# A change to a kernel

A Trainium2 kernel in Tile for eight cores. Each change is traced through the code before it is run; then its result is given, and at the end why.

## The inputs

From the reference program:

~~~python
kernel_name = 'mk_perceiver_d1_seqx_r4_9c2898'
~~~

The reference program's inputs, by name, type and shape, before any split over the cores:

~~~text
x: bfloat16 [16, 64, 1024]
ctx_4096: bfloat16 [16, 1024, 1024]
L0_xattn_x1_scale: bfloat16 [1]
L0_xattn_x1_zp: bfloat16 [1]
L0_xattn_x2_scale: bfloat16 [1]
L0_xattn_x2_zp: bfloat16 [1]
L0_attn_Wqkv: bfloat16 [1024, 1088]
L0_attn_Wo: bfloat16 [1024, 1024]
L0_ffn_weight: bfloat16 [1024, 1024]
L0_ffn_bias: bfloat16 [1024]
L0_ffn_gate_w: bfloat16 [8, 1024]
L0_ffn_in_channel_scale: bfloat16 [8, 1024]
L0_ffn_out_channel_scale: bfloat16 [8, 1024]
~~~

## The kernel

This version passes the check below.

~~~python
import numpy as np
import ml_dtypes
import concourse.tile as tile
from concourse import mybir
from concourse.libnrt import PhysicalAddress, get_dma_mask_from_physical, logical_to_physical_core_id
F32 = mybir.dt.float32
BF = mybir.dt.bfloat16
HF = mybir.dt.float16
ALU = mybir.AluOpType
ACT = mybir.ActivationFunctionType
AX = mybir.AxisListType
ENG = mybir.EngineType
NEG = -1e30
EPS = 1e-5
MAGIC = 1024.0
def input_shard_spec():
    ax = ("core_a", "core_b", "hbm")
    return {"x": (ax, None, None), "ctx_4096": (ax, None, None), "L0_ffn_weight": (ax, None)}
def _consts():
    bf = ml_dtypes.bfloat16
    r = np.arange(64)
    mB = np.where(r[None, :] > r[:, None], NEG, 0.0)
    slopes = 2.0 ** (-0.25 * (np.arange(32) + 1.0))
    def pad(m):
        o = np.zeros((128, m.shape[1]))
        o[:m.shape[0]] = m
        return o
    dd = np.concatenate([np.eye(64), np.eye(64)], axis=1)
    bl = np.concatenate([dd, np.ones((3, 128))])
    tl = np.concatenate([dd, np.tile(np.tile(r, 2)[None, :], (3, 1))])
    main = np.concatenate([np.eye(128), pad(mB), pad(mB.T), pad(bl), pad(tl)], axis=1).astype(bf)
    def split3(v):
        v = v.astype(np.float64)
        hi = v.astype(bf)
        r1 = v - hi.astype(np.float64)
        lo = r1.astype(bf)
        return np.stack([hi, lo, (r1 - lo.astype(np.float64)).astype(bf)])
    order = [hb * 4 + j for j in range(4) for hb in range(8)]
    sB = split3((slopes[order][:, None] * r[None, :]).reshape(-1))
    sT = split3(np.repeat(slopes[order], 64))
    rows = np.concatenate([sB, sT], axis=1).astype(bf)
    return main, rows
def kernel(tc, ins, outs):
    nc = tc.nc
    V, S, G, T = nc.vector, nc.scalar, nc.gpsimd, nc.tensor
    out = outs[0]
    x_d, ctx_d = ins["x"], ins["ctx_4096"]
    wqkv_d, wo_d = ins["L0_attn_Wqkv"], ins["L0_attn_Wo"]
    w_d, bias_d, gw_d = ins["L0_ffn_weight"], ins["L0_ffn_bias"], ins["L0_ffn_gate_w"]
    ics_d, ocs_d = ins["L0_ffn_in_channel_scale"], ins["L0_ffn_out_channel_scale"]
    main_np, rows_np = _consts()
    main_d = nc.inline_tensor(main_np, name="k_main")
    rows_d = nc.inline_tensor(rows_np, name="k_rows")
    with tc.tile_pool(name="sb", bufs=1) as sb, \
         tc.tile_pool(name="ps", bufs=1, space=tile.bass.MemoryType.PSUM) as ps:
        def bank(i, shape, dt=F32):
            return ps.tile(shape, dt, tag=f"bank{i}", name=f"bank{i}")
        def st(shape, dt, name):
            return sb.tile(shape, dt, name=name)
        S.preload_act_table_set("natural_log_exp_and_others")
        def load(q, o, i):
            return q.dma_start(out=o, in_=i)
        x_sb = st([128, 1024], BF, "x_sb")
        sc = st([128, 4], BF, "sc")
        main = st([128, 512], BF, "main")
        wsh = st([128, 1024], BF, "wsh")
        wqkv = st([128, 8, 1088], BF, "wqkv")
        wo = st([128, 8, 1024], BF, "wo")
        bias = st([128, 1024], BF, "bias")
        NCH, CW = 4, 256
        ctx = [st([128, 2, 8, CW], BF, f"ctx{c}") for c in range(NCH)]
        snames = ["L0_xattn_x1_scale", "L0_xattn_x1_zp", "L0_xattn_x2_scale", "L0_xattn_x2_zp"]
        pieces = [(c, k0, b) for c in range(NCH) for k0 in (0, 4) for b in range(2)]
        def load_piece(c, k0, b):
            load(nc.sync, ctx[c][:, b, k0:k0 + 4],
                 ctx_d[b, k0 * 128:(k0 + 4) * 128, c * CW:(c + 1) * CW].rearrange("(kt p) n -> p kt n", p=128))
        load(nc.sync, x_sb[:], x_d[:, :, :].rearrange("b s d -> (b s) d"))
        load(nc.gpsimd, sc[:, 1:2], ins[snames[1]][:].partition_broadcast(128))
        for i in (2, 3, 0):
            load(nc.scalar, sc[:, i:i + 1], ins[snames[i]][:].partition_broadcast(128))
        for p in pieces:
            load_piece(*p)
        for i in range(2):
            load(nc.sync, wqkv[:, 2 * i:2 * i + 2], wqkv_d[i * 256:(i + 1) * 256, :].rearrange("(kt p) n -> p kt n", p=128))
        load(nc.sync, wsh[:], w_d[:, :])
        woS = st([128, 1024], BF, "woS")
        pid = nc.sync.partition_id()
        load(nc.sync, woS[:], wo_d[:, :].rearrange("(g blk d) n -> blk g d n", g=4, blk=8)[tile.bass.ds(pid, 1)].rearrange("a g d n -> (a g) d n"))
        for i in range(2, 4):
            load(nc.sync, wqkv[:, 2 * i:2 * i + 2], wqkv_d[i * 256:(i + 1) * 256, :].rearrange("(kt p) n -> p kt n", p=128))
        wo_v = wo_d[:, :].rearrange("(g blk d) n -> g d blk n", g=4, blk=8)
        for g in range(4):
            load(nc.sync, wo[g * 32:(g + 1) * 32], wo_v[g])
        load(nc.sync, bias[:], bias_d[:].partition_broadcast(128))
        cB = st([67, 32, 64], BF, "cB")
        cT = st([67, 32, 64], BF, "cT")
        load(nc.gpsimd, main[:, 0:128], main_d[:, 0:128])
        load(nc.gpsimd, main[:, 128:512], main_d[:, 128:512])
        load(nc.gpsimd, cB[64:67].rearrange("p a b -> p (a b)"), rows_d[:, 0:2048])
        load(nc.gpsimd, cT[64:67].rearrange("p a b -> p (a b)"), rows_d[:, 2048:4096])
        gw = st([8, 1024], BF, "gw")
        load(nc.gpsimd, gw[:], gw_d[:, :])
        ics = st([8, 1024], BF, "ics")
        load(nc.gpsimd, ics[:], ics_d[:, :])
        ocs = st([8, 1024], BF, "ocs")
        load(nc.gpsimd, ocs[:], ocs_d[:, :])
        ident = main[:, 0:128]
        blh = main[0:67, 256:384]
        tlh = main[0:67, 384:512]
        epst = st([128, 1], F32, "epst")
        vz = st([128, 2, 33], BF, "vz")
        scf = st([128, 4], F32, "scf")
        s1, z1, s2, z2 = (scf[:, i:i + 1] for i in range(4))
        der = st([128, 8], F32, "der")
        inv1, inv2, zm1, zm2, s12, nsz = (der[:, i:i + 1] for i in range(6))
        bn1 = st([128, 2, 6], F32, "bn1")
        bn2 = st([128, 4, 6], F32, "bn2")
        mv1 = st([128, 2], F32, "mv1")
        mv2 = st([128, 2], F32, "mv2")
        lr1 = st([128, 2], F32, "lr1")
        lr2 = st([128, 2], F32, "lr2")
        ab = st([128, 2], F32, "ab")
        qa = st([128, 1024], HF, "qa")
        q1c = st([128, 1024], HF, "q1c")
        rs = st([128, 2], F32, "rs")
        identh = st([128, 128], HF, "identh")
        q1T = st([128, 8, 128], HF, "q1T")
        xb = st([128, 1024], F32, "xb")
        x1 = st([128, 1024], F32, "x1")
        gwT = st([128, 8, 8], BF, "gwT")
        wmine = st([128, 1024], BF, "wmine")
        wall = st([128, 8, 1024], BF, "wall")
        wbmine = st([128, 16], BF, "wbmine")
        wball = st([128, 8, 16], BF, "wball")
        every = st([128, 8, 1024], BF, "every")
        mine = st([128, 1024], BF, "mine")
        xn = st([128, 1024], BF, "xn2")
        xT = st([128, 8, 128], BF, "xT2")
        nmr = st([128, 1], F32, "nmr")
        wk4 = st([128, 8, 4, 32], BF, "wk4")
        qT = st([128, 8, 128], BF, "qT")
        kT = st([128, 128], BF, "kT")
        nm = st([128, 32], BF, "nm")
        mxS = st([128, 128], BF, "mxS")
        PT = st([128, 4, 8, 64], BF, "PT")
        rd = st([128, 4, 8], F32, "rd")
        av = st([128, 4, 8, 32], BF, "av")
        aT = st([128, 8, 128], BF, "aT")
        wbf = st([128, 1], F32, "wbf")
        x1m = st([128, 1024], BF, "x1m")
        onesb = st([128, 1], BF, "onesb")
        def rstd(lr, var, **kw):
            S.activation(lr[:, 0:1], var, ACT.Ln, bias=epst[:], **kw)
            S.activation(lr[:, 1:2], lr[:, 0:1], ACT.Exp, scale=-0.5)
            return lr[:, 1:2]
        def piece_ap(i):
            c, k0, b = pieces[i]
            raw = ctx[c][:, b, k0:k0 + 4]
            return raw, raw.bitcast(HF)
        def qscale(i, eng):
            raw, qf = piece_ap(i)
            if eng is not S:
                eng.tensor_scalar(qf, raw, inv2, zm2, ALU.mult, ALU.add)
            else:
                S.activation(qf, raw, ACT.Identity, bias=zm2, scale=inv2)
        def qclip(i):
            _, qf = piece_ap(i)
            V.tensor_scalar(qf, qf, MAGIC, MAGIC + 255.0, ALU.max, ALU.min)
        def filler(n, o):
            for _ in range(n):
                T.matmul(o, lhsT=ident, rhs=main[:, 0:256], start=True, stop=True, skip_group_check=True)
        def s1_mm(c, k0):
            for kt in range(k0, k0 + 4):
                for b in range(2):
                    T.matmul(acc[c][b * 64:(b + 1) * 64], lhsT=q1T[:, kt, b * 64:(b + 1) * 64], rhs=ctx[c][:, b, kt].bitcast(HF),
                             start=kt == 0, stop=kt == 7)
        def evac1(c):
            sl = slice(c * CW, (c + 1) * CW)
            V.scalar_tensor_tensor(x1[:, sl], acc[c][:], s12, xb[:, sl], ALU.mult, ALU.add)
            V.bn_stats(bn2[:, c], x1[:, sl])
        with tc.manual_schedule(engines={ENG.PE, ENG.Activation, ENG.DVE}), \
             tc.collective(replica_groups=[list(range(8))], shared_outs=[wball[:], wall[:], every[:]], sems=6) as cc:
            with tc.manual_schedule(engines={ENG.Pool}):
                V.memset(epst[:], EPS)
                G.memset(onesb[:], 1.0)
                V.memset(vz[:], 0.0)
                V.memset(vz[0:64, 0, 32:33], 1.0)
                V.memset(vz[64:128, 1, 32:33], 1.0)
                for i in range(2):
                    V.bn_stats(bn1[:, i], x_sb[:, i * 512:(i + 1) * 512])
                V.bn_aggr(mv1[:], bn1[:])
                m1, r1 = mv1[:, 0:1], rstd(lr1, mv1[:, 1:2])
                V.tensor_copy(scf[:, 2:4], sc[:, 2:4])
                V.reciprocal(inv2, s2)
                V.tensor_scalar(zm2, z2, MAGIC, None, ALU.add)
                qscale(0, V)
                qscale(1, S)
                V.tensor_copy(scf[:, 0:2], sc[:, 0:2])
                V.reciprocal(inv1, s1)
                V.tensor_scalar(zm1, z1, MAGIC, None, ALU.add)
                qclip(0)
                V.tensor_tensor(ab[:, 0:1], r1, inv1, ALU.mult)
                V.tensor_tensor(s12, s1, s2, ALU.mult)
                V.scalar_tensor_tensor(ab[:, 1:2], ab[:, 0:1], m1, zm1, ALU.mult, ALU.subtract)
                V.scalar_tensor_tensor(nsz, s12, -1.0, zm2, ALU.mult, ALU.mult)
                V.tensor_scalar(qa[:], x_sb[:], ab[:, 0:1], ab[:, 1:2], ALU.mult, ALU.subtract)
                qscale(2, S)
                qscale(3, G)
                V.tensor_copy(identh[:], ident)
                V.tensor_scalar(qa[:], qa[:], MAGIC, MAGIC + 255.0, ALU.max, ALU.min)
                qclip(1)
                V.tensor_scalar(q1c[:], qa[:], zm1, None, ALU.subtract)
                qt = bank(4, [128, 8, 128], HF)
                for kt in range(8):
                    T.transpose(qt[:, kt], q1c[:, kt * 128:(kt + 1) * 128], identh[:])
                qscale(4, V)
                qclip(2)
                qscale(5, S)
                qclip(4)
                S.copy(q1T[:, 0:4], qt[:, 0:4])
                V.tensor_copy(q1T[:, 4:8], qt[:, 4:8])
                ones = st([128, 1], HF, "ones")
                G.memset(ones[:], 1.0)
                rsp = bank(5, [128, 1])
                fb = bank(7, [128, 256])
                acc = [bank(c, [128, CW]) for c in range(NCH)]
                qclip(3)
                qscale(7, G)
                qscale(6, S)
                s1_mm(0, 0)
                for kt in range(8):
                    T.matmul(rsp[:], lhsT=q1T[:, kt], rhs=ones[:], start=kt == 0, stop=kt == 7)
                qscale(8, V)
                qclip(5)
                V.tensor_tensor(rs[:, 1:2], rsp[:], nsz, ALU.mult)
                onef = st([128, 1], F32, "onef")
                V.memset(onef[:], 1.0)
                for c in range(4):
                    sl = slice(c * 256, c * 256 + 256)
                    G.tensor_scalar(xb[:, sl], x_sb[:, sl], onef[:], rs[:, 1:2], ALU.mult, ALU.add)
                s1_mm(0, 4)
                filler(2, fb[:])
                qscale(9, S)
                qclip(8)
                qclip(6)
                qclip(7)
                s1_mm(1, 0)
                filler(2, fb[:])
                qscale(10, S)
                qclip(9)
                evac1(0)
                s1_mm(1, 4)
                filler(2, fb[:])
                qscale(11, G)
                qscale(12, S)
                qscale(13, S)
                qclip(10)
                evac1(1)
                s1_mm(2, 0)
                filler(2, fb[:])
                qclip(12)
                qclip(11)
                s1_mm(2, 4)
                filler(2, fb[:])
                qscale(14, V)
                qclip(13)
                qclip(14)
                s1_mm(3, 0)
                qscale(15, V)
                qclip(15)
                filler(1, fb[:])
                s1_mm(3, 4)
                evac1(2)
                evac1(3)
                G.tensor_copy(cB[0:64], main[0:64, 128:192].unsqueeze(1).to_broadcast([64, 32, 64]))
                G.tensor_copy(cT[0:64], main[0:64, 192:256].unsqueeze(1).to_broadcast([64, 32, 64]))
            sB = []
            for j in range(4):
                s = bank(4 + j, [128, 8, 64])
                T.matmul(s[:], lhsT=blh, rhs=cB[:, j * 8:(j + 1) * 8], start=True, stop=False, skip_group_check=True)
                sB.append(s)
            kv = bank(1, [128, 512])
            V.bn_aggr(mv2[:], bn2[:])
            m2, r2 = mv2[:, 0:1], rstd(lr2, mv2[:, 1:2])
            V.scalar_tensor_tensor(nmr[:], m2, -1.0, r2, ALU.mult, ALU.mult)
            V.tensor_scalar(xn[:, 0:512], x1[:, 0:512], m2, r2, ALU.subtract, ALU.mult)
            S.activation(xn[:, 512:768], x1[:, 512:768], ACT.Identity, bias=nmr[:], scale=r2)
            V.tensor_scalar(xn[:, 768:1024], x1[:, 768:1024], m2, r2, ALU.subtract, ALU.mult)
            tpa = bank(0, [128, 8, 128], BF)
            fk = kv[:, 192:448]
            filler(2, fk)
            tpw = bank(2, [128, 8, 128], BF)
            for ht in range(8):
                T.transpose(tpw[:, ht], wsh[:, ht * 128:(ht + 1) * 128], ident)
            tpg = bank(3, [128, 8, 8], BF)
            for kt in range(8):
                T.transpose(tpg[:, kt], gw[:, kt * 128:(kt + 1) * 128], ident[0:8, 0:8])
            filler(4, fk)
            for kt in range(8):
                T.transpose(tpa[:, kt], xn[:, kt * 128:(kt + 1) * 128], ident)
                if kt == 3:
                    filler(1, fk)
            S.copy(gwT[:], tpg[:])
            S.activation(wmine[:, 0:1024], tpw[:].rearrange("p a b -> p (a b)"), ACT.Sign)
            V.tensor_copy(xT[:, 0:4], tpa[:, 0:4])
            V.tensor_copy(xT[:, 4:8], tpa[:, 4:8])
            filler(3, fk)
            S.activation(woS[:], woS[:], ACT.Identity, scale=-1.0 / 1024.0, accum_out=wbf[:])
            S.activation(wbmine[:], wbf[:].to_broadcast([128, 16]), ACT.Copy)
            inc = cc.remote_dma_broadcast_einops(
                wball[:], wbmine[:],
                remote_sem=cc.sems[0], repeat="R p f -> S p R f")
            cc.wait_inc(cc.sems[0], inc, acquire=[wball[:]])
            inc = cc.remote_dma_broadcast_einops(
                wall[:], wmine[:],
                remote_sem=cc.sems[5], repeat="R p f -> S p R f")
            cc.wait_inc(cc.sems[5], inc, acquire=[wall[:]])
            for i in range(4):
                wk_ins = G.tensor_copy(wk4[:, 2 * i:2 * i + 2], wqkv[:, 2 * i:2 * i + 2, 1024:1056].unsqueeze(2).to_broadcast([128, 2, 4, 32]))
            qp = [bank(2, [128, 4, 128]), bank(3, [128, 4, 128])]
            for kt in range(8):
                f, l = kt == 0, kt == 7
                T.matmul(kv[:, 0:128], lhsT=wk4[:, kt].rearrange("p a b -> p (a b)"), rhs=xT[:, kt], start=f, stop=l, skip_group_check=True)
                for m in (4, 5, 6, 7, 0, 1, 2, 3):
                    T.matmul(qp[m // 4][:, m % 4], lhsT=wqkv[:, kt, m * 128:(m + 1) * 128], rhs=xT[:, kt],
                             start=f and m % 4 == 0, stop=l, skip_group_check=True)
                T.matmul(kv[:, 128:160], lhsT=xT[:, kt], rhs=wqkv[:, kt, 1056:1088], start=False, stop=l, skip_group_check=True)
            S.activation(kT[:], kv[:, 0:128], ACT.Copy, scale=32.0 ** -0.5)
            S.copy(qT[:, 4:8], qp[1][:])
            V.tensor_copy(qT[:, 0:4], qp[0][:])
            for b in range(2):
                bp = slice(b * 64, (b + 1) * 64)
                S.copy(vz[bp, b, 0:32], kv[bp, 128:160])
            sT = [bank(j, [128, 8, 64]) for j in range(4)]
            def sT_const(j):
                T.matmul(sT[j][:], lhsT=tlh, rhs=cT[:, j * 8:(j + 1) * 8], start=True, stop=False, skip_group_check=True)
            filler(5, sT[0][:, 0:4])
            sT_const(0)
            for hb in range(8):
                for j in range(4):
                    for b in range(2):
                        jp, bq = slice(32 * j, 32 * j + 32), slice(64 * b, 64 * b + 64)
                        T.matmul(sB[j][bq, hb], lhsT=qT[jp, hb, bq], rhs=kT[jp, bq], start=False, stop=hb == 7,
                                 skip_group_check=True, tile_position=(32 * j, 64 * b))
            for j in range(1, 4):
                sT_const(j)
            def sT_qk(j):
                for b in range(2):
                    jp, bq = slice(32 * j, 32 * j + 32), slice(64 * b, 64 * b + 64)
                    T.matmul(sT[j][bq], lhsT=kT[jp, bq], rhs=qT[jp, :, bq], start=False, stop=False,
                             skip_group_check=True, tile_position=(32 * j, 64 * b))
            mp, pv = [None] * 4, [None] * 4
            def vmax(j):
                V.tensor_reduce(nm[:, j * 8:(j + 1) * 8], sB[j][:], AX.X, ALU.max, negate=True)
            def mx_T(j):
                mp[j] = bank(4 + j, [128, 128], BF)
                T.transpose(mp[j][32 * j:32 * j + 8, :], nm[:, j * 8:(j + 1) * 8], ident)
            def mx_copy(j, eng):
                p8 = slice(32 * j, 32 * j + 8)
                (S.copy if eng is S else V.tensor_copy)(mxS[p8, :], mp[j][p8, :])
            def sel(j):
                p8 = slice(32 * j, 32 * j + 8)
                for hb in range(8):
                    for b in range(2):
                        bq = slice(64 * b, 64 * b + 64)
                        T.matmul(sT[j][bq, hb], lhsT=ident[p8, 32 * j + hb:32 * j + hb + 1].to_broadcast([8, 64]), rhs=mxS[p8, bq],
                                 start=False, stop=hb == 7, skip_group_check=True, tile_position=(32 * j, 64 * b))
            def exp(j):
                S.activation(PT[:, j], sT[j][:], ACT.Exp)
            def PV(j):
                pv[j] = bank(4 + j, [128, 8, 33]) if j else pv4[:, 0:264].rearrange("p (a b) -> p a b", b=33)
                for hb in range(8):
                    for b in range(2):
                        T.matmul(pv[j][b * 64:(b + 1) * 64, hb], lhsT=PT[:, j, hb], rhs=vz[:, b], start=True, stop=True, skip_group_check=True)
            def norm(j):
                V.reciprocal(rd[:, j], pv[j][:, :, 32])
                V.tensor_tensor(av[:, j].rearrange("p (h g) d -> p g h d", h=2),
                                pv[j][:, :, 0:32].rearrange("p (g h) d -> p g h d", h=2),
                                rd[:, j].rearrange("p (g h) -> p g h", h=2).unsqueeze(3).to_broadcast([128, 4, 2, 32]), ALU.mult)
            def a_T(j):
                for half in range(2):
                    T.transpose(tpx[:, 4 * half + j], av[:, j, half * 4:half * 4 + 4].rearrange("p a b -> p (a b)"), ident)
            def a_copy(j, eng):
                (S.copy if eng is S else V.tensor_copy)(aT[:, j:j + 5:4], tpx[:, j:j + 5:4])
            opb = [None] * 4
            def Wo(c, j):
                if j == 0:
                    opb[c] = bank(c, [128, 2, 128])
                for blk in (j, j + 4):
                    for i in range(2):
                        T.matmul(opb[c][:, i], lhsT=wo[:, blk, (2 * c + i) * 128:(2 * c + i + 1) * 128], rhs=aT[:, blk],
                                 start=blk == 0 and i == 0, stop=False, skip_group_check=True)
            def mean(j):
                for blk in (j, j + 4):
                    T.matmul(mo[:], lhsT=aT[:, blk], rhs=wball[:, blk, 0:1], start=blk == 0, stop=blk == 7)
            def x1_T(c):
                for i in range(2):
                    T.matmul(opb[c][:, i], lhsT=x1m[:, (2 * c + i) * 128:(2 * c + i + 1) * 128], rhs=ident,
                             start=False, stop=True, skip_group_check=True)
            vmax(0)
            vmax(1)
            mx_T(0)
            mx_copy(0, S)
            for j in range(4):
                sT_qk(j)
            vmax(2)
            vmax(3)
            mx_T(1)
            mx_copy(1, S)
            sel(0)
            exp(0)
            pv4 = bank(4, [128, 512])
            def pf(n):
                for _ in range(n):
                    T.matmul(pv4[:], lhsT=ident, rhs=main[:], start=True, stop=True, skip_group_check=True)
            mx_T(2)
            mx_copy(2, V)
            sel(1)
            exp(1)
            pf(1)
            mx_T(3)
            mx_copy(3, V)
            PV(0)
            norm(0)
            sel(2)
            exp(2)
            sel(3)
            exp(3)
            PV(1)
            norm(1)
            tpx = bank(4, [128, 8, 128], BF)
            a_T(0)
            a_copy(0, S)
            PV(2)
            norm(2)
            Wo(0, 0)
            Wo(1, 0)
            PV(3)
            norm(3)
            a_T(1)
            a_copy(1, S)
            Wo(2, 0)
            Wo(3, 0)
            a_T(2)
            a_copy(2, S)
            for c in range(4):
                Wo(c, 1)
            a_T(3)
            a_copy(3, S)
            for c in range(4):
                Wo(c, 2)
            mo = bank(5, [128, 1])
            cm = st([128, 1], F32, "cm")
            for j in range(4):
                mean(j)
            V.tensor_tensor(cm[:], mo[:], m2, ALU.subtract)
            for c in range(4):
                sl = slice(c * 256, c * 256 + 256)
                V.tensor_scalar(x1m[:, sl], x1[:, sl], cm[:], None, ALU.add)
            x3T = st([128, 8, 128], BF, "x3T")
            sqT = st([128, 8, 128], BF, "sqT")
            Wo(0, 3)
            Wo(1, 3)
            Wo(2, 3)
            x1_T(0)
            x1_T(1)
            Wo(3, 3)
            x1_T(2)
            x1_T(3)
            lg = bank(6, [128, 8])
            ss = bank(7, [128, 1])
            def logit(c):
                for kt in (2 * c, 2 * c + 1):
                    T.matmul(lg[:], lhsT=x3T[:, kt], rhs=gwT[:, kt], start=kt == 0, stop=kt == 7)
            def sumsq(c):
                for kt in (2 * c, 2 * c + 1):
                    T.matmul(ss[:], lhsT=sqT[:, kt], rhs=onesb[:, 0:1], start=kt == 0, stop=kt == 3)
            for c in range(4):
                k2 = slice(2 * c, 2 * c + 2)
                if c % 2 == 0:
                    V.tensor_copy(x3T[:, k2], opb[c][:])
                else:
                    S.copy(x3T[:, k2], opb[c][:])
            for c in range(4):
                k2 = slice(2 * c, 2 * c + 2)
                if c % 2 == 0:
                    V.tensor_tensor(sqT[:, k2], x3T[:, k2], x3T[:, k2], ALU.mult)
                elif c == 1:
                    G.tensor_tensor(sqT[:, k2], x3T[:, k2], x3T[:, k2], ALU.mult)
                else:
                    S.activation(sqT[:, k2], x3T[:, k2], ACT.Square)
            x2t = bank(5, [128, 8, 128], BF)
            ff = bank(4, [128, 256])
            logit(0)
            logit(1)
            filler(2, ff[:])
            logit(2)
            logit(3)
            filler(1, ff[:])
            sumsq(0)
            sumsq(2)
            filler(1, ff[:])
            sumsq(3)
            sumsq(1)
            for kt in range(8):
                T.transpose(x2t[:, kt], x3T[:, kt], ident)
            lr3 = st([128, 2], F32, "lr3")
            r3 = rstd(lr3, ss[:], scale=1.0 / 1024.0)
            nmx = st([128, 2], F32, "nmx")
            V.tensor_reduce(nmx[:, 0:1], lg[:], AX.X, ALU.max, negate=True)
            lgs = st([128, 8], F32, "lgs")
            V.tensor_scalar(lgs[:], lg[:], nmx[:, 0:1], None, ALU.add)
            E_ = st([128, 8], BF, "E_")
            filler(3, ff[:])
            Z = st([128, 4], F32, "Z")
            S.activation(E_[:], lgs[:], ACT.Exp, scale=r3, accum_out=Z[:, 0:1])
            x2b = st([128, 1024], F32, "x2b")
            def resid(half):
                sl = slice(half * 512, half * 512 + 512)
                V.scalar_tensor_tensor(x2b[:, sl], x2t[:, half * 4:half * 4 + 4].rearrange("p a b -> p (a b)"), cm[:], bias[:, sl],
                                       ALU.subtract, ALU.add)
            resid(0)
            rp = bank(3, [8, 128], BF)
            T.transpose(rp[:], E_[:], ident)
            filler(2, ff[:])
            ET = st([8, 128], BF, "ET")
            V.tensor_copy(ET[:], rp[:])
            V.reciprocal(Z[:, 1:2], Z[:, 0:1])
            G.tensor_scalar(Z[:, 3:4], r3, Z[:, 1:2], Z[:, 1:2], ALU.mult, ALU.mult)
            xsT = st([128, 8, 128], BF, "xsT")
            isp = [bank(0, [128, 4, 128]), bank(1, [128, 4, 128])]
            for half in range(2):
                for k4 in range(4):
                    kt = half * 4 + k4
                    T.matmul(isp[half][:, k4], lhsT=ics[:, kt * 128:(kt + 1) * 128], rhs=ET[:], start=True, stop=True)
                for q in range(2):
                    V.tensor_tensor(xsT[:, half * 4 + 2 * q:half * 4 + 2 * q + 2], isp[half][:, 2 * q:2 * q + 2],
                                    x3T[:, half * 4 + 2 * q:half * 4 + 2 * q + 2], ALU.mult)
            resid(1)
            osc = st([128, 1024], F32, "osc")
            def oscale(half):
                sl = slice(half * 512, half * 512 + 512)
                osp = bank(2 if half == 0 else 3, [128, 512])
                T.matmul(osp[:], lhsT=ET[:], rhs=ocs[:, sl], start=True, stop=True)
                S.activation(osc[:, sl], osp[:], ACT.Copy, scale=Z[:, 3:4])
            tmp = st([128, 1024], F32, "tmp")
            for c in range(4):
                sl = slice(c * 256, c * 256 + 256)
                y = bank((6, 7, 0, 1)[c], [128, 2, 128])
                for kt in range(8):
                    if c == 0 and kt in (0, 2):
                        oscale(kt // 2)
                    T.matmul(y[:], lhsT=xsT[:, kt], rhs=wall[:, 2 * c:2 * c + 2, kt * 128:(kt + 1) * 128], start=kt == 0, stop=kt == 7)
                V.tensor_tensor(tmp[:, sl], y[:].rearrange("p a b -> p (a b)"), osc[:, sl], ALU.mult)
                V.tensor_tensor(mine[:, sl], tmp[:, sl], x2b[:, sl], ALU.add)
            outv = out[:, :, :].rearrange("(r b) s d -> (b s) r d", r=8)
            for arm in tc.SwitchCoreId([ENG.Pool, ENG.SP], n=128):
                rank = arm.logical % 8
                root = PhysicalAddress.from_phys(
                    logical_to_physical_core_id(arm.logical - rank, arm.node_id_4), node_id=arm.node_id_4)
                if rank == 0:
                    cc.wait_entry_barrier(synchronizes=[every[:]])
                    for c in range(4):
                        sl = slice(c * 256, c * 256 + 256)
                        mask = 0
                        tot = 0
                        for r in range(1, 8):
                            ph = logical_to_physical_core_id(arm.logical + r, arm.node_id_4)
                            tot += bin(get_dma_mask_from_physical(ph, int(arm) % 128)).count("1")
                        nc.sync.dma_start(out=outv[:, 0, sl], in_=mine[:, sl])
                        cc.wait_inc(cc.sems[1 + c], tot, acquire=[every[:, :, sl]])
                        nc.sync.dma_start(out=outv[:, 1:8, sl], in_=every[:, 1:8, sl])
                else:
                    m = get_dma_mask_from_physical(int(arm) % 128, root.phys)
                    for c in range(4):
                        sl = slice(c * 256, c * 256 + 256)
                        cc.remote_dma(every[:, rank, sl], mine[:, sl], remote_sem=cc.sems[1 + c],
                                      pid=root.pnc, routing_id=root.rid, dma_engine_mask=m)
~~~

## The check

Each version is built for the chip and then run in the instruction-level simulator with its race detector on. The run must end, and the outputs must be finite and agree with the reference within bounds. A version can fail by a data race, a semaphore race, a deadlock, NaN or inf, wrong values, a read of memory that it has not written, or a refusal by the build. The simulator fills memory that was never written with NaN and refuses most reads of bytes that still belong to an earlier tile. Tile gives a tile its slot at its first write; tiles of one tag take their slots in the order in which the code first writes them, while other ready work may be reordered; a deadlock over slots is found when the kernel is built.

## Change 1, to the kernel above

~~~diff
--- before.py
+++ after.py
@@ -28,7 +28,8 @@
     dd = np.concatenate([np.eye(64), np.eye(64)], axis=1)
     bl = np.concatenate([dd, np.ones((3, 128))])
     tl = np.concatenate([dd, np.tile(np.tile(r, 2)[None, :], (3, 1))])
-    main = np.concatenate([np.eye(128), pad(mB), pad(mB.T), pad(bl), pad(tl)], axis=1).astype(bf)
+    bones = np.kron(np.eye(2), np.ones((64, 64)))
+    main = np.concatenate([np.eye(128), pad(mB), pad(mB.T), pad(bl), pad(tl), bones, dd.T], axis=1).astype(bf)
     def split3(v):
         v = v.astype(np.float64)
         hi = v.astype(bf)
@@ -62,7 +63,7 @@
             return q.dma_start(out=o, in_=i)
         x_sb = st([128, 1024], BF, "x_sb")
         sc = st([128, 4], BF, "sc")
-        main = st([128, 512], BF, "main")
+        main = st([128, 704], BF, "main")
         wsh = st([128, 1024], BF, "wsh")
         wqkv = st([128, 8, 1088], BF, "wqkv")
         wo = st([128, 8, 1024], BF, "wo")
@@ -95,7 +96,7 @@
         cB = st([67, 32, 64], BF, "cB")
         cT = st([67, 32, 64], BF, "cT")
         load(nc.gpsimd, main[:, 0:128], main_d[:, 0:128])
-        load(nc.gpsimd, main[:, 128:512], main_d[:, 128:512])
+        load(nc.gpsimd, main[:, 128:704], main_d[:, 128:704])
         load(nc.gpsimd, cB[64:67].rearrange("p a b -> p (a b)"), rows_d[:, 0:2048])
         load(nc.gpsimd, cT[64:67].rearrange("p a b -> p (a b)"), rows_d[:, 2048:4096])
         gw = st([8, 1024], BF, "gw")
@@ -107,6 +108,8 @@
         ident = main[:, 0:128]
         blh = main[0:67, 256:384]
         tlh = main[0:67, 384:512]
+        bones = main[:, 512:640]
+        dd = main[:, 640:704]
         epst = st([128, 1], F32, "epst")
         vz = st([128, 2, 33], BF, "vz")
         scf = st([128, 4], F32, "scf")
@@ -141,7 +144,7 @@
         qT = st([128, 8, 128], BF, "qT")
         kT = st([128, 128], BF, "kT")
         nm = st([128, 32], BF, "nm")
-        mxS = st([128, 128], BF, "mxS")
+        dg = st([128, 4, 8, 64], BF, "dg")
         PT = st([128, 4, 8, 64], BF, "PT")
         rd = st([128, 4, 8], F32, "rd")
         av = st([128, 4, 8, 32], BF, "av")
@@ -349,22 +352,14 @@
                     jp, bq = slice(32 * j, 32 * j + 32), slice(64 * b, 64 * b + 64)
                     T.matmul(sT[j][bq], lhsT=kT[jp, bq], rhs=qT[jp, :, bq], start=False, stop=False,
                              skip_group_check=True, tile_position=(32 * j, 64 * b))
-            mp, pv = [None] * 4, [None] * 4
+            pv = [None] * 4
             def vmax(j):
                 V.tensor_reduce(nm[:, j * 8:(j + 1) * 8], sB[j][:], AX.X, ALU.max, negate=True)
-            def mx_T(j):
-                mp[j] = bank(4 + j, [128, 128], BF)
-                T.transpose(mp[j][32 * j:32 * j + 8, :], nm[:, j * 8:(j + 1) * 8], ident)
-            def mx_copy(j, eng):
-                p8 = slice(32 * j, 32 * j + 8)
-                (S.copy if eng is S else V.tensor_copy)(mxS[p8, :], mp[j][p8, :])
-            def sel(j):
-                p8 = slice(32 * j, 32 * j + 8)
-                for hb in range(8):
-                    for b in range(2):
-                        bq = slice(64 * b, 64 * b + 64)
-                        T.matmul(sT[j][bq, hb], lhsT=ident[p8, 32 * j + hb:32 * j + hb + 1].to_broadcast([8, 64]), rhs=mxS[p8, bq],
-                                 start=False, stop=hb == 7, skip_group_check=True, tile_position=(32 * j, 64 * b))
+            def diag(j):
+                V.tensor_tensor(dg[:, j], dd.unsqueeze(1).to_broadcast([128, 8, 64]),
+                                nm[:, j * 8:(j + 1) * 8].unsqueeze(2).to_broadcast([128, 8, 64]), ALU.mult)
+            def sub_max(j):
+                T.matmul(sT[j][:], lhsT=bones, rhs=dg[:, j], start=False, stop=True, skip_group_check=True)
             def exp(j):
                 S.activation(PT[:, j], sT[j][:], ACT.Exp)
             def PV(j):
@@ -382,10 +377,7 @@
                     T.transpose(tpx[:, 4 * half + j], av[:, j, half * 4:half * 4 + 4].rearrange("p a b -> p (a b)"), ident)
             def a_copy(j, eng):
                 (S.copy if eng is S else V.tensor_copy)(aT[:, j:j + 5:4], tpx[:, j:j + 5:4])
-            opb = [None] * 4
             def Wo(c, j):
-                if j == 0:
-                    opb[c] = bank(c, [128, 2, 128])
                 for blk in (j, j + 4):
                     for i in range(2):
                         T.matmul(opb[c][:, i], lhsT=wo[:, blk, (2 * c + i) * 128:(2 * c + i + 1) * 128], rhs=aT[:, blk],
@@ -397,46 +389,34 @@
                 for i in range(2):
                     T.matmul(opb[c][:, i], lhsT=x1m[:, (2 * c + i) * 128:(2 * c + i + 1) * 128], rhs=ident,
                              start=False, stop=True, skip_group_check=True)
-            vmax(0)
-            vmax(1)
-            mx_T(0)
-            mx_copy(0, S)
             for j in range(4):
-                sT_qk(j)
-            vmax(2)
-            vmax(3)
-            mx_T(1)
-            mx_copy(1, S)
-            sel(0)
-            exp(0)
-            pv4 = bank(4, [128, 512])
-            def pf(n):
-                for _ in range(n):
-                    T.matmul(pv4[:], lhsT=ident, rhs=main[:], start=True, stop=True, skip_group_check=True)
-            mx_T(2)
-            mx_copy(2, V)
-            sel(1)
-            exp(1)
-            pf(1)
-            mx_T(3)
-            mx_copy(3, V)
-            PV(0)
+                vmax(j)
+                diag(j)
+                if j == 0:
+                    for i in range(4):
+                        sT_qk(i)
+                    pv4 = bank(4, [128, 512])
+                    def pf(n):
+                        for _ in range(n):
+                            T.matmul(pv4[:, 264:512], lhsT=ident, rhs=main[:, 0:248], start=True, stop=True, skip_group_check=True)
+                pf(2)
+                sub_max(j)
+                exp(j)
+                if j in (1, 2):
+                    PV(j - 1)
             norm(0)
-            sel(2)
-            exp(2)
-            sel(3)
-            exp(3)
-            PV(1)
+            PV(2)
             norm(1)
-            tpx = bank(4, [128, 8, 128], BF)
+            tpx = bank(0, [128, 8, 128], BF)
+            opb = [bank((4, 1, 2, 3)[c], [128, 2, 128]) for c in range(4)]
             a_T(0)
             a_copy(0, S)
-            PV(2)
             norm(2)
+            filler(1, opb[1][:])
+            PV(3)
+            norm(3)
             Wo(0, 0)
             Wo(1, 0)
-            PV(3)
-            norm(3)
             a_T(1)
             a_copy(1, S)
             Wo(2, 0)
~~~

### Trace

1. The hunks in order.
- `_consts`: `main` gains `bones` (128 columns) and `dd.T` (64 columns).
- The SBUF tile `main` grows from 512 to 704 columns, and its second gpsimd load becomes 128:704.
- Views `bones` = 512:640 and `dd` = 640:704 are added.
- `mxS` (256 B) is replaced by `dg` [128,4,8,64] BF (4096 B).
- `mx_T`, `mx_copy` and `sel` go, with the `mp` tiles in banks 4..7. `diag` (DVE) and `sub_max` (PE, into `sT[j]`, banks 0..3) come.
- `opb` is no longer made inside `Wo`.
- The softmax sequence becomes a loop. `pf` writes only `pv4[:, 264:512]`. `tpx` moves from bank 4 to bank 0 and `opb[0]` from bank 0 to bank 4. One filler goes into `opb[1]`.

2. Constant shapes. The parts are 128+64+64+128+128 = 512 columns, `np.kron(eye(2), ones((64,64)))` is [128,128], and `dd` is [64,128], so `dd.T` is [128,64]. The total is 704, all with 128 rows. `blh` and `tlh` keep columns 256:384 and 384:512. The loads cover 0:128 and 128:704, so both new views are written by DMA under the tile `main` before `diag(0)` and `sub_max(0)`. No remaining line uses `main[:]` at its full width: `filler` uses 0:256 and `pf` now uses 0:248.

3. Does the new algebra give the old value? `dd.T[p,k]` is 1 when k = p mod 64. So `dg[p,j,hb,k]` = nm[p, 8j+hb] when k = p mod 64, otherwise 0. Then `sub_max` computes out[m,hb,k] = sum over p of bones[p,m]·dg[p,hb,k]. For m in block b the only surviving p is 64b+k, which gives nm[64b+k, 8j+hb]. In `sT` the partition is the key (`lhsT=kT[jp, bq]`) and the free index is the query, so query k of batch b receives its own negated maximum. The old `sel` broadcast `mxS[32j+hb, 64b+k]`, the same number. For m=70, hb=3, k=5, j=2 the source is nm[69, 19], which is batch 1, query 5.

4. Can 0·nm be NaN or lose digits? `nm` is the negated maximum over a causal row in which key ≤ query is unmasked, so it is finite and moderate. The products are nm or 0 and are exact in BF. The -1e30 mask is already in `sT` from `tlh`/`cT`, and adding nm leaves it hugely negative, so Exp gives 0. This matches the old arithmetic.

5. `diag` operands. Output `dg[:, j]` is [128,8,64]. One input is [128,64] unsqueezed at axis 1, the other [128,8] unsqueezed at axis 2, and both broadcast to [128,8,64]. Everything is SBUF, starts at partition 0 and is bf16. The two SBUF inputs start in one quadrant, so the hang condition that the Trainium skill gives for the Vector engine (VectorE: DVE Perf Modes) is not met. The read of `nm` just after the DVE write by `vmax(j)` needs a semaphore on the same engine; both are tracked tile accesses, for which Tile emits the wait.

6. Accumulation in `sT[j]`. `sT_const(j)` has start=True over 128 partitions × 512 columns, `sT_qk(j)` start=False, `sub_max(j)` start=False over the whole bank. The bits are set everywhere, so both add. `sub_max` has 512 output columns, one bank. Could it collide with `sT_qk`, which uses row tile 32j? `sub_max(j)` uses all 128 rows, including that row group, so it is not a disjoint row tile running beside it. The same bank already takes a 67-row `sT_const` before the tiled write. Between the two stand other PE matmuls, and `sub_max` also waits for `diag`. The suspicion closes on the shared row group.

7. Bank 4 with `pf` and `PV(0)`. Trip j=0: `vmax(0)` reads `sB[0]`, then `pf(2)` makes the first write of `pv4`, which gets the slot after that read. The width is 512-264 = 248 = width of `main[:, 0:248]`. Trip j=1: `pf(2)`, `sub_max(1)`, `exp(1)`, `PV(0)` into columns 0:264 (8×33). Trips j=2 and 3: `pf(2)` runs again with start=True while `pv4[:,0:264]` holds unread results. Does that destroy them? By the skill's PSUM page, first_mm clears bits over the bank but not data, and nothing accumulates onto these columns later. The written columns 264..511 are disjoint from 0..263. The old full-width `pf` would have overwritten them; the narrowed slice is what protects them. `norm(0)` reads columns 0..263 after the last `pf`, and Tile orders same-bank accesses of two engines in one tile.

8. Other `pv` banks. `PV(1)` in trip j=2 first writes bank 5, whose `sB[1]` was read by `vmax(1)`. `PV(2)` takes bank 6 after `vmax(2)`, `PV(3)` bank 7 after `vmax(3)`. Calls are PV 0, 1 in the loop and 2, 3 after it; norms 0..3 all occur after their PV. The intermediate `mp` tiles are gone with every reader.

9. Bank 0: `sT[0]` → `tpx` → `isp[0]` → `y`. `tpx` is first written by `a_T(0)`, after `exp(0)`. Its size is 8·128·2 = 2048 B, one bank. Its last reader is `a_copy(3)`, long before `isp[0]`. Bank 4: `pv4` → `opb[0]` → `ff`. `opb[0]` is first written by `Wo(0,0)`, after `norm(0)`; its last reader is the V copy into `x3T`, and `ff` is first written after `logit(1)`, which needs that copy anyway. Banks 1, 2, 3 go from `sT[c]` to `opb[c]` after `exp(c)`, in written order.

10. `filler(1, opb[1][:])` writes [128,2,128] from 256 columns; a three-dimensional output with flat `main[:, 0:256]` is also what `filler(5, sT[0][:, 0:4])` issues, and the element counts are equal. Its data must not survive: `Wo(1,0)` opens with start=True at blk 0, i 0, clearing the bank's bits, and the i=1 write finds clear bits and overwrites. The later x1_T adds as before.

11. Deadlock walk in written order. PE: `pf` waits vmax(0), sub_max(j) waits diag(j), PV(0) waits exp(0), PV(1) exp(1), PV(2) exp(2), a_T(0) norm(0), filler exp(1), PV(3) exp(3), Wo(0,0) a_copy(0). DVE: vmax/diag 0..3, then norms 0, 1, 2, 3, each waiting on an earlier PE line. ACT: exp 0..3, then a_copy(0). Every wait points to an earlier line, so no cycle forms. `norm(1)` needs PV(1) from trip 2; `norm(2)` needs PV(2), written above it.

12. Names. `Wo`, `x1_T` and `a_T` close over `opb` and `tpx`, both assigned before the first call. `pv4` is assigned in trip 0, before PV(0). `mxS` and `mp` have no remaining use. SBUF growth is 384+4096-256 = 4224 B; the large tiles sum to about 184 KB, well under the roughly 208 KiB usable.

13. Weighing: no fault was found. The riskiest new access is `pf(2)` in trips 2 and 3 beside live `PV(0)` results in bank 4, closed by `pv4[:, 264:512]` together with clearing bits only. The forecast is that the version passes.

Verdict before the run: it passes the check (chance of passing: 92 in 100).

### Result

The version passed the check.

## Why change 1 passed

A near version produced NaN or inf:

~~~text
concourse.bass_interp.WorkerFailure: Worker process crashed during simulation: 1 (exit code 1), 2 (exit code 1), 3 (exit code 1), 4 (exit code 1), 5 (exit code 1), 6 (exit code 1), 7 (exit code 1), 8 (exit code 1)
Worker 1 raised bass_rust.NonfiniteError: rd_193 has 28640 nonfinite elements, 87.40234375%
(The other workers' errors are in this exception's `raised`, and on stderr.)
~~~

From that version to this one:

~~~diff
--- before.py
+++ after.py
@@ -399,6 +399,6 @@
                     def pf(n):
                         for _ in range(n):
-                            T.matmul(pv4[:], lhsT=ident, rhs=main[:, 0:512], start=True, stop=True, skip_group_check=True)
-                pf(1)
+                            T.matmul(pv4[:, 264:512], lhsT=ident, rhs=main[:, 0:248], start=True, stop=True, skip_group_check=True)
+                pf(2)
                 sub_max(j)
                 exp(j)
~~~

The place most easily broken is bank 4. `pv4` holds `PV(0)` in columns 0 to 263, while `norm(0)` comes only after the loop, so the `pf` calls of trips 2 and 3 run between them. The write `pv4[:, 264:512]` misses those columns. The skill page on PSUM says that a `first_mm` matmul clears bits over the bank, not data, and nothing accumulates onto the `PV(0)` results afterwards.

The near version wrote `pv4[:]` with `ident` times `main[:, 0:512]`, so `norm(0)` took the reciprocal of constants. It reads column 32 of each group of 33: columns 32, 65, 98, 131, 164, 197, 230 and 263 of `main`. Their nonzero entries number 1, 1, 1 (identity), 3 and 36 (`mB`), 58 and 25 (`mB.T`) and 4 (`bl`). That is 129 of 1024, leaving 895 zeros whose reciprocal is infinite. 895/1024 is the printed 87.40234375%, and `rd_193` is the tile that `norm` writes. This rule comes from the code and the message together.

The kernel before the change also had a full-width `pf(1)`, but it stood before `PV(0)`, and `norm(0)` followed before any other `pf`. That order protected it.

The trace in hindsight. Step 7 decided it: it named the live `PV(0)` columns, the later `pf` trips and the slice that keeps them apart, and the near run confirms that a full-width write destroys them. One reason in step 9 is misplaced: the V copy that last reads `opb[0]` fills `x3T[:, 0:2]`, which `logit(0)` reads, while `logit(1)` reads `x3T[:, 2:4]`, filled by the ScalarE copy. The order still holds, because `logit(0)` also stands before the first `ff` write. The result settles for the simulator the new maximum subtraction of step 3 and the slot order of steps 8, 9 and 11. Step 6 rests partly on inference: the Trainium skill forbids two different row tiles in one bank at once, and how a full-array matmul such as `sub_max` behaves beside a 32-row tile is inferred. That point on the chip is not run.

To carry over. When a filler matmul moves into a loop and shares a PSUM tile with results read only after the loop, check that its output columns miss the live ones on every later trip. Bits cleared over the bank do no harm to finished results, but overwritten data does.
